# A change to a kernel

A Trainium2 kernel in raw Bass. Each change is traced through the code before it is run; then its result is given, and at the end why.

## The inputs

The reference program's inputs, by name, type and shape:

~~~text
r_dense_x: float32 [2048, 128]
ids: int32 [2048, 26]
tbl_0: float32 [12500, 128]
tbl_1: float32 [1250, 128]
tbl_2: float32 [12500, 128]
tbl_3: float32 [125000, 128]
tbl_4: float32 [12500, 128]
tbl_5: float32 [12500, 128]
tbl_6: float32 [1000, 128]
tbl_7: float32 [12500, 128]
tbl_8: float32 [1000, 128]
tbl_9: float32 [1250, 128]
tbl_10: float32 [12500, 128]
tbl_11: float32 [1000, 128]
tbl_12: float32 [1000, 128]
tbl_13: float32 [1000, 128]
tbl_14: float32 [1000, 128]
tbl_15: float32 [1250, 128]
tbl_16: float32 [1250, 128]
tbl_17: float32 [1250, 128]
tbl_18: float32 [1250, 128]
tbl_19: float32 [1250, 128]
tbl_20: float32 [1250, 128]
tbl_21: float32 [1000, 128]
tbl_22: float32 [1000, 128]
tbl_23: float32 [1250, 128]
tbl_24: float32 [1000, 128]
tbl_25: float32 [1000, 128]
W_top1: float32 [479, 512]
b_top1: float32 [512]
W_top2: float32 [512, 256]
b_top2: float32 [256]
W_top3: float32 [256, 1]
~~~

## The kernel

This version passes the check below.

~~~python
from contextlib import ExitStack
import numpy as np
import concourse.bass as bass
from concourse import mybir
from concourse.alu_op_type import AluOpType as ALU
ACT = mybir.ActivationFunctionType
F32 = mybir.dt.float32
F32R = mybir.dt.float32r
I32 = mybir.dt.int32
P = 128
B = 2048
D = 128
F = 26
TILES = B // P
CT = 2
CHUNKS = TILES // CT
CS = CT * P
Q = 32
QUADS = P // Q
ONE_HOT = [6, 8, 11, 12, 13, 14, 21, 22]
GATHERED = [f for f in range(F) if f not in ONE_HOT]
NO, NG = len(ONE_HOT), len(GATHERED)
ROWS = 1000
KT = 8
RP = ROWS // KT
DENSE = 26
ORDER = GATHERED + [DENSE] + ONE_HOT
NF = F + 1
NROW = NG + 1
GROUP = 4
GROUPS = [list(range(g, min(g + GROUP, NROW))) for g in range(0, NROW, GROUP)]
NGR = len(GROUPS)
GS = NF - 1
PK = (NF - 1) // 2
PAIRS = PK * NF
ZT = [(s, min(P, PAIRS - s)) for s in range(0, PAIRS, P)]
H1, H2 = 512, 256
T1, T2 = H1 // P, H2 // P
OH_RING = 16
UNITS = NO * KT
TR_USES = NO + CT * NGR
RAWS = 4
PARTS = 16
assert UNITS % OH_RING == 0 and PAIRS == NF * (NF - 1) // 2
def build(nc, t_, out):
    ctx = ExitStack()
    with ctx:
        def sb(name, shape, dt=F32):
            return ctx.enter_context(nc.sbuf_tensor(name, shape, dt))
        def pb(name, shape):
            return ctx.enter_context(nc.psum_tensor(name, shape, F32))
        def sem(name):
            return ctx.enter_context(nc.semaphore(name))
        gather_ids = [sb(f"gather_ids{t}", [P, F], I32) for t in range(CT)]
        rows = [sb(f"rows{t}", [P, NROW, D]) for t in range(CT)]
        xt = [sb(f"xt{t}", [P, P, NF]) for t in range(CT)]
        dense_t = [sb(f"dense_t{t}", [P, P]) for t in range(CT)]
        onehot_ids = sb("onehot_ids", [P, NO, CS], I32)
        ids_from = sb("ids_from", [P, NO, CS])
        onehot = sb("onehot", [P, OH_RING, CS], F32R)
        raw = [sb(f"raw{i}", [P, KT, D]) for i in range(RAWS)]
        table = sb("table", [P, NO, 2, KT, D], F32R)
        first_i = sb("first_i", [P, 1], I32)
        first = sb("first", [P, 1])
        ident = sb("ident", [P, P])
        lower = sb("lower", [P, PK, PK])
        zs = sb("zs", [P, GS, Q])
        packed = sb("packed", [P, PK, NF])
        zt = sb("zt", [P, len(ZT), P])
        h1 = sb("h1", [P, T1, P])
        h2 = sb("h2", [P, T2, P])
        w1 = sb("w1", [P, len(ZT) + 1, H1])
        w2 = sb("w2", [P, T1, H2])
        cols = sb("cols", [P, T1 + T2 + T2])
        y = sb("y", [P, TILES])
        ps_tr = [pb(f"ps_tr{i}", [P, 512]) for i in range(2)]
        ps_gram = [pb(f"ps_gram{t}", [P, Q, Q]) for t in range(CT)]
        ps_zt = pb("ps_zt", [P, 512])
        ps_mlp = pb("ps_mlp", [P, 512])
        ps_y = ps_zt[:, len(ZT) * P:len(ZT) * P + 1]
        s_gids = [sem(f"s_gids{t}") for t in range(CT)]
        s_oids = sem("s_oids")
        s_from = sem("s_from")
        s_dense = [sem(f"s_dense{t}") for t in range(CT)]
        s_rows = [[sem(f"s_rows{t}_{g}") for g in range(NGR)] for t in range(CT)]
        s_raw = [sem(f"s_raw{i}") for i in range(RAWS)]
        s_w = sem("s_w")
        s_cols = sem("s_cols")
        s_out = sem("s_out")
        s_ident = sem("s_ident")
        s_const = sem("s_const")
        s_first = sem("s_first")
        s_high = sem("s_high")
        s_low = sem("s_low")
        s_unit = sem("s_unit")
        s_unit_used = sem("s_unit_used")
        s_tr = sem("s_tr")
        s_evac = sem("s_evac")
        s_gram = sem("s_gram")
        s_zero = sem("s_zero")
        s_zs = sem("s_zs")
        s_pack1 = sem("s_pack1")
        s_packed = sem("s_packed")
        s_ztps = sem("s_ztps")
        s_zt = sem("s_zt")
        s_h1ps = sem("s_h1ps")
        s_h1 = sem("s_h1")
        s_h2ps = sem("s_h2ps")
        s_h2 = sem("s_h2")
        s_yps = sem("s_yps")
        s_y = sem("s_y")
        s_carrier = {e: sem(f"s_carrier_{e}") for e in ("dve", "pool", "sp")}
        dense_v = t_["r_dense_x"].rearrange("(p t) d -> p t d", t=TILES)
        ids_v = t_["ids"].rearrange("(p t) f -> p t f", t=TILES)
        def use_of_table(c, j):
            return j if isinstance(c, int) and c == 0 else (c * TR_USES) + (NGR + j)
        def use_of_group(c, t, g):
            return NO + g if t == 0 else (c * TR_USES) + (NO + t * NGR + g)
        def table_bank(c, j):
            return ps_tr[use_of_table(0 if isinstance(c, int) and c == 0 else 2, j) % 2]
        def group_bank(t, g):
            return ps_tr[use_of_group(0, t, g) % 2]
        groups = [f"T{g}" for g in range(NGR)]
        rest = " ".join(groups[4:])
        AFTER_LOOKUP = f"Z T0 3 L1 T1 4 T2 L2 2 T3 L3 3 {rest} 4".split()
        AFTER_GRAM = f"2 T0 2 T1 3 Z 1 T2 2 L1 T3 3 L2 {rest} 2 L3 1".split()
        LAST = f"T0 T1 Z T2 L1 T3 L2 L3 {rest}".split()
        def schedule(t, mlp, turn):
            order = AFTER_GRAM if t else AFTER_LOOKUP
            return [w for w in order if w.isdigit() or (turn if w[0] == "T" else mlp)]
        def tile_of(c, t, what):
            if what[0] == "T":
                return c, t + 1, int(what[1:])
            return (c, t - 1) if t > 0 else (c - 1, CT - 1)
        def row_copies(c, t, g):
            return ((c + t // CT) + 1) * (16 * len([r for r in GROUPS[g] if r < NG]))
        block = ctx.enter_context(nc.Block())
        @block.sync
        def _(sp):
            def load_gather_ids(c, t):
                sp.dma_start(gather_ids[t][:, :], ids_v[:, bass.ds(c * CT + t, 1), :].rearrange("p o f -> p (o f)")
                             ).then_inc(s_gids[t], 16)
            def load_dense(c, t):
                sp.dma_start(rows[t][:, NG, :], dense_v[:, bass.ds(c * CT + t, 1), :].rearrange("p o d -> p (o d)")
                             ).then_inc(s_dense[t], 16)
            def load_onehot_ids(c):
                sp.dma_start(onehot_ids[:, :, :].rearrange("p a s -> p (a s)"),
                             t_["ids_onehot"][bass.ds(c, 1), :].to_broadcast([P, NO * CS])).then_inc(s_oids, 16)
            def ahead(c):
                for t in range(CT):
                    for g in range(NGR):
                        n = len([r for r in GROUPS[g] if r < NG])
                        if n:
                            sp.wait_ge(s_rows[t][g], (c + 1) * (16 * n))
                            sp.sem_inc(s_carrier["sp"], 1)
                    load_gather_ids(c + 1, t)
                    if t == 0:
                        sp.wait_ge(s_from, c + 1)
                        sp.sem_inc(s_carrier["sp"], 1)
                        load_onehot_ids(c + 1)
                    sp.wait_ge(s_tr, (c * CT + (t + 1)) * NGR)
                    sp.sem_inc(s_carrier["sp"], 1)
                    load_dense(c + 1, t)
            for t in range(CT):
                load_gather_ids(0, t)
            for j, f in enumerate(ONE_HOT):
                if j >= RAWS:
                    sp.wait_ge(s_low, j - RAWS + 1)
                sp.dma_start(raw[j % RAWS][0:RP, :, :], t_[f"tbl_{f}"].rearrange("(p k) d -> p k d", k=KT)
                             ).then_inc(s_raw[j % RAWS], 16)
                if j == 0:
                    load_onehot_ids(0)
                    sp.dma_start(cols[:, :], t_["cols"]).then_inc(s_cols, 16)
            for t in range(CT):
                load_dense(0, t)
            full = sum(n == P for _, n in ZT)
            sp.dma_start(w1[:, 0:full, :], t_["w1"][0:full * P, :].rearrange("(k p) n -> p k n", p=P)).then_inc(s_w, 16)
            sp.dma_start(w1[0:ZT[-1][1], full, :], t_["w1"][full * P:PAIRS, :]).then_inc(s_w, 16)
            sp.dma_start(w1[:, len(ZT), :], t_["w1"][PAIRS:PAIRS + D, :]).then_inc(s_w, 16)
            sp.dma_start(w2[:, :, :], t_["W_top2"].rearrange("(k p) n -> p k n", p=P)).then_inc(s_w, 16)
            ahead(0)
            with sp.Fori(1, CHUNKS - 1) as c:
                ahead(c)
            sp.wait_ge(s_y, TILES)
            sp.dma_start(out.rearrange("(p t) o -> p (t o)", t=TILES), y[:, :]).then_inc(s_out, 16)
            sp.wait_ge(s_out, 16)
        @block.gpsimd
        def _(pool):
            def gather(c):
                for t in range(CT):
                    pool.wait_ge(s_gids[t], (c + 1) * 16)
                    if not isinstance(c, int) or c > 0:
                        pool.wait_ge(s_tr, ((c - 1) * CT + (t + 1)) * NGR)
                    pool.sem_inc(s_carrier["pool"], 1)
                    for r, f in enumerate(GATHERED):
                        pool.indirect_dma_start(
                            rows[t][:, r, :], None, t_[f"tbl_{f}"],
                            bass.IndirectOffsetOnAxis(ap=gather_ids[t][:, f:f + 1], axis=0)
                        ).then_inc(s_rows[t][r // GROUP], 16)
            pool.iota(first_i[:, :], pattern=[[0, 1]], base=0, channel_multiplier=-KT).then_inc(s_const, 1)
            pool.memset(ident[:, :], 0.0).then_inc(s_ident, 1)
            pool.memset(lower[:, :, :], 1.0).then_inc(s_const, 1)
            pool.wait_ge(s_ident, 1)
            pool.affine_select(out=ident[:, :], in_=ident[:, :], compare_op=ALU.not_equal, fill=1.0,
                               base=0, pattern=[[-1, P]], channel_multiplier=1).then_inc(s_ident, 1)
            pool.wait_ge(s_const, 2)
            pool.affine_select(out=lower[:, :, :], in_=lower[:, :, :], compare_op=ALU.is_gt, fill=0.0,
                               base=1, pattern=[[1, PK], [-1, PK]], channel_multiplier=0).then_inc(s_const, 1)
            gather(0)
            with pool.Fori(1, CHUNKS) as c:
                gather(c)
        @block.vector
        def _(dve):
            def make_units(c, lo, hi):
                for u in range(lo, hi):
                    j, k = divmod(u, KT)
                    if not isinstance(c, int) or c > 0:
                        dve.wait_ge(s_unit_used, (c - 1) * UNITS + (UNITS + u - OH_RING + 1))
                    elif u >= OH_RING:
                        dve.wait_ge(s_unit_used, u - OH_RING + 1)
                    nc.vector.tensor_scalar(onehot[0:RP, u % OH_RING, :], ids_from[0:RP, j, :],
                                            float(k), None, ALU.is_equal).then_inc(s_unit, 1)
            def units_start(c):
                dve.wait_ge(s_from, c + 1)
                make_units(c, 0, OH_RING)
            def pack(c, t):
                dve.wait_ge(s_gram, c * CT + (t + 1))
                nc.vector.transpose(zs[:, :, :], ps_gram[t][:, :, 0:GS].rearrange("p s g -> p g s")).then_inc(s_zs, 1)
                dve.wait_ge(s_zs, c * CT + (t + 1))
                if t > 0 or not isinstance(c, int) or c > 0:
                    dve.wait_ge(s_ztps, c * CT + t)
                nc.vector.tensor_copy(packed[:, :, :], zs[:, GS - 1:GS - 1 - PK:-1, NF - 1::-1][:, :, 0:NF]
                                      ).then_inc(s_pack1, 1)
                dve.wait_ge(s_pack1, c * CT + (t + 1))
                dve.sem_inc(s_carrier["dve"], 1)
                nc.vector.copy_predicated(packed[:, :, 0:PK], lower[:, :, :].bitcast(I32), zs[:, 0:PK, 0:PK]
                                          ).then_inc(s_packed, 1)
            for t in range(CT):
                nc.vector.memset(ps_gram[t][:, :, :], 0.0).then_inc(s_zero, 1)
            dve.wait_ge(s_const, 1)
            nc.vector.tensor_copy(first[:, :], first_i[:, :]).then_inc(s_first, 1)
            for j in range(NO):
                dve.wait_ge(s_high, j + 1)
                nc.vector.tensor_tensor(table[0:RP, j, 1, :, :], raw[j % RAWS][0:RP, :, :],
                                        table[0:RP, j, 0, :, :].bitcast(F32), ALU.subtract).then_inc(s_low, 1)
                if j == 0:
                    dve.wait_ge(s_from, 1)
                make_units(0, j * KT, (j + 1) * KT)
            dve.wait_ge(s_const, 3)
            pack(0, 0)
            units_start(1)
            def chunk(c):
                pack(c - 1, CT - 1)
                make_units(c, OH_RING, UNITS)
                for t in range(CT - 1):
                    pack(c, t)
            with dve.Fori(1, CHUNKS - 1) as c:
                chunk(c)
                units_start(c + 1)
            chunk(CHUNKS - 1)
            pack(CHUNKS - 1, CT - 1)
        @block.scalar
        def _(act):
            def evac_table(c, j):
                act.wait_ge(s_unit_used, c * UNITS + (j + 1) * KT)
                if j == 0 and (not isinstance(c, int) or c > 0):
                    act.wait_ge(s_gram, c * CT)
                for t in range(CT):
                    i = nc.scalar.copy(xt[t][:, :, NROW + j], table_bank(c, j)[:, t * P:(t + 1) * P])
                i.then_inc(s_evac, 1)
            def evac_tables(c):
                for j in range(NO):
                    evac_table(c, j)
            def shift_ids(c):
                act.wait_ge(s_oids, (c + 1) * 16)
                if not isinstance(c, int) or c > 0:
                    act.wait_ge(s_unit, c * UNITS)
                nc.scalar.activation(ids_from[0:RP, :, :], onehot_ids[0:RP, :, :], ACT.Identity,
                                     bias=first[0:RP, :]).then_inc(s_from, 1)
            def evac_group(c, t, g):
                act.wait_ge(s_tr, (c * CT + t) * NGR + (g + 1))
                if g == 0 and (t >= CT or not isinstance(c, int) or c > 0):
                    act.wait_ge(s_gram, c * CT + (t - CT + 1))
                n, a = len(GROUPS[g]), GROUPS[g][0]
                bank, x = group_bank(t, g), xt[t % CT]
                if NG in GROUPS[g]:
                    k = GROUPS[g].index(NG)
                    nc.scalar.copy(dense_t[t % CT][:, :], bank[:, k * P:(k + 1) * P])
                nc.scalar.copy(x[:, :, a:a + n].rearrange("p s f -> p f s"),
                               bank[:, 0:n * P].rearrange("p (f s) -> p f s", f=n)).then_inc(s_evac, 1)
            def evac_zt(c, t):
                act.wait_ge(s_ztps, c * CT + (t + 1))
                full = sum(n == P for _, n in ZT)
                nc.scalar.copy(zt[:, 0:full, :].rearrange("p k s -> p (k s)"), ps_zt[:, 0:full * P])
                nc.scalar.copy(zt[0:ZT[-1][1], full, :], ps_zt[0:ZT[-1][1], full * P:(full + 1) * P]).then_inc(s_zt, 1)
            def relu1(c, t):
                act.wait_ge(s_h1ps, c * CT + (t + 1))
                for j in range(T1):
                    i = nc.scalar.activation(h1[:, j, :], ps_mlp[:, j * P:(j + 1) * P], ACT.Relu,
                                             bias=cols[:, j:j + 1])
                i.then_inc(s_h1, 1)
            def relu2(c, t):
                act.wait_ge(s_h2ps, c * CT + (t + 1))
                for j in range(T2):
                    i = nc.scalar.activation(h2[:, j, :], ps_mlp[:, j * P:(j + 1) * P], ACT.Relu,
                                             bias=cols[:, T1 + j:T1 + j + 1])
                i.then_inc(s_h2, 1)
            def keep_y(c, t):
                act.wait_ge(s_yps, c * CT + (t + 1))
                nc.scalar.copy(y[:, bass.ds(c * CT + t, 1)], ps_y).then_inc(s_y, 1)
            work = {"Z": evac_zt, "L1": relu1, "L2": relu2, "L3": keep_y, "T": evac_group}
            def do(c, t, what):
                work[what.rstrip("01234") if what[0] == "T" else what](*tile_of(c, t, what))
            def step(c, t, mlp=True, turn=True):
                for what in schedule(t, mlp, turn):
                    if not what.isdigit():
                        do(c, t, what)
            def high(j):
                act.wait_ge(s_raw[j % RAWS], 16 * (j // RAWS + 1))
                nc.scalar.copy(table[0:RP, j, 0, :, :], raw[j % RAWS][0:RP, :, :]).then_inc(s_high, 1)
            high(0)
            act.wait_ge(s_first, 1)
            shift_ids(0)
            for j in range(1, min(RAWS, NO)):
                high(j)
            act.wait_ge(s_cols, 16)
            for j in range(NO):
                evac_table(0, j)
                if j + RAWS < NO:
                    high(j + RAWS)
            for g in range(NGR):
                evac_group(0, 0, g)
            step(0, 0, mlp=False)
            shift_ids(1)
            step(0, 1)
            with act.Fori(1, CHUNKS - 1) as c:
                evac_tables(c)
                step(c, 0)
                shift_ids(c + 1)
                step(c, 1)
            evac_tables(CHUNKS - 1)
            step(CHUNKS - 1, 0, turn=False)
            for what in LAST:
                do(CHUNKS - 1, 0 if what[0] == "T" else 1, what)
            for what in ("Z", "L1", "L2", "L3"):
                work[what](CHUNKS - 1, CT - 1)
        @block.tensor
        def _(pe):
            def bank_free(use):
                if not isinstance(use, int) or use >= 2:
                    pe.wait_ge(s_evac, use - 1)
            def lookup(c):
                for j in range(NO):
                    bank_free(use_of_table(c, j))
                    for k in range(KT):
                        pe.wait_ge(s_unit, c * UNITS + (j * KT + k + 1))
                        if isinstance(c, int) and c == 0 and k == 0:
                            pe.wait_ge(s_low, j + 1)
                        for part in range(2):
                            i = nc.tensor.matmul(table_bank(c, j)[:, 0:CS], table[0:RP, j, part, k, :],
                                                 onehot[0:RP, (j * KT + k) % OH_RING, :],
                                                 start=(k == 0 and part == 0), stop=(k == KT - 1 and part == 1))
                        i.then_inc(s_unit_used, 1)
            def turn(c, t, g):
                bank_free(use_of_group(c, t, g))
                if any(r < NG for r in GROUPS[g]):
                    pe.wait_ge(s_rows[t % CT][g], row_copies(c, t, g))
                if NG in GROUPS[g]:
                    pe.wait_ge(s_dense[t % CT], ((c + t // CT) + 1) * 16)
                for k, r in enumerate(GROUPS[g]):
                    i = nc.tensor.transpose(group_bank(t, g)[:, k * P:(k + 1) * P], rows[t % CT][:, r, :], ident[:, :])
                i.then_inc(s_tr, 1)
            def gram(c, t, lo, hi):
                if lo == 0:
                    pe.wait_ge(s_evac, use_of_group(c, t + 1, 0))
                    if not isinstance(c, int) or c > 0:
                        pe.wait_ge(s_zs, (c - 1) * CT + (t + 1))
                    else:
                        pe.wait_ge(s_zero, CT)
                for s in range(lo, hi):
                    for q in range(QUADS):
                        i = nc.tensor.matmul(ps_gram[t][q * Q:q * Q + GS, s, 0:GS], xt[t][:, q * Q + s, 0:GS],
                                             xt[t][:, q * Q + s, 1:NF], start=True, stop=True)
                if hi == Q:
                    i.then_inc(s_gram, 1)
            def turn_pairs(c, t):
                pe.wait_ge(s_packed, c * CT + (t + 1))
                if t > 0 or not isinstance(c, int) or c > 0:
                    pe.wait_ge(s_y, c * CT + t)
                flat = packed[:, :, :].rearrange("p k i -> p (k i)")
                for k, (a, n) in enumerate(ZT):
                    i = nc.tensor.transpose(ps_zt[0:n, k * P:(k + 1) * P], flat[:, a:a + n], ident[:, :])
                i.then_inc(s_ztps, 1)
            def layer1(c, t):
                pe.wait_ge(s_zt, c * CT + (t + 1))
                if t > 0 or not isinstance(c, int) or c > 0:
                    pe.wait_ge(s_h2, c * CT + t)
                else:
                    pe.wait_ge(s_w, 16 * 4)
                for j in range(T1):
                    for k in range(len(ZT) + 1):
                        n = ZT[k][1] if k < len(ZT) else D
                        x = zt[0:n, k, :] if k < len(ZT) else dense_t[t][:, :]
                        i = nc.tensor.matmul(ps_mlp[:, j * P:(j + 1) * P], w1[0:n, k, j * P:(j + 1) * P], x,
                                             start=(k == 0), stop=(k == len(ZT)))
                i.then_inc(s_h1ps, 1)
            def layer2(c, t):
                pe.wait_ge(s_h1, c * CT + (t + 1))
                for j in range(T2):
                    for k in range(T1):
                        i = nc.tensor.matmul(ps_mlp[:, j * P:(j + 1) * P], w2[:, k, j * P:(j + 1) * P], h1[:, k, :],
                                             start=(k == 0), stop=(k == T1 - 1))
                i.then_inc(s_h2ps, 1)
            def layer3(c, t):
                pe.wait_ge(s_h2, c * CT + (t + 1))
                for k in range(T2):
                    i = nc.tensor.matmul(ps_y, h2[:, k, :], cols[:, T1 + T2 + k:T1 + T2 + k + 1],
                                         start=(k == 0), stop=(k == T2 - 1))
                i.then_inc(s_yps, 1)
            work = {"Z": turn_pairs, "L1": layer1, "L2": layer2, "L3": layer3, "T": turn}
            def do(c, t, what):
                work[what.rstrip("01234") if what[0] == "T" else what](*tile_of(c, t, what))
            def step(c, t, mlp=True, turn=True):
                done = 0
                for what in schedule(t, mlp, turn):
                    if what.isdigit():
                        gram(c, t, done, done + int(what) * (Q // PARTS))
                        done += int(what) * (Q // PARTS)
                    else:
                        do(c, t, what)
                assert done == Q
            pe.wait_ge(s_ident, 2)
            pe.wait_ge(s_cols, 16)
            lookup(0)
            for g in range(NGR):
                turn(0, 0, g)
            step(0, 0, mlp=False)
            step(0, 1)
            with pe.Fori(1, CHUNKS - 1) as c:
                lookup(c)
                step(c, 0)
                step(c, 1)
            lookup(CHUNKS - 1)
            step(CHUNKS - 1, 0, turn=False)
            for what in LAST:
                do(CHUNKS - 1, 0 if what[0] == "T" else 1, what)
            gram(CHUNKS - 1, 1, 0, Q)
            for what in ("Z", "L1", "L2", "L3"):
                work[what](CHUNKS - 1, CT - 1)
def pair_row(a, b):
    f, g = min(a, b), max(a, b)
    return f * NF - f * (f + 1) // 2 + (g - f - 1)
def kernel(**inputs):
    import concourse.bacc as bacc
    from concourse.bass_utils import run_bass_kernel_spmd
    nc = bacc.Bacc("TRN2", target_bir_lowering=False, num_devices=1)
    x = {name: np.ascontiguousarray(a) for name, a in inputs.items()}
    slots = [(i, k) if i < k else (NF - 1 - i, NF - k) for k in range(1, PK + 1) for i in range(NF)]
    perm = [pair_row(ORDER[f], ORDER[g]) for f, g in slots] + list(range(PAIRS, PAIRS + D))
    arrays = {name: x[name] for name in ["r_dense_x", "ids", "W_top2"] + [f"tbl_{f}" for f in range(F)]}
    arrays["w1"] = x["W_top1"][perm]
    arrays["cols"] = np.ascontiguousarray(np.concatenate(
        [x["b_top1"].reshape(T1, P), x["b_top2"].reshape(T2, P), x["W_top3"].reshape(T2, P)]).T)
    ids = x["ids"].reshape(P, CHUNKS, CT, F)[:, :, :, ONE_HOT]
    arrays["ids_onehot"] = np.ascontiguousarray(ids.transpose(1, 3, 2, 0)).reshape(CHUNKS, NO * CS)
    t_ = {n: nc.dram_tensor(f"in_{n}", a.shape, mybir.dt.from_np(a.dtype), kind="ExternalInput").ap()
          for n, a in arrays.items()}
    out = nc.dram_tensor("out_y", (B, 1), F32, kind="ExternalOutput").ap()
    build(nc, t_, out)
    r = run_bass_kernel_spmd(nc, [{f"in_{n}": a for n, a in arrays.items()}], core_ids=[0])
    return r.results[0]["out_y"]
~~~

## The check

Each version is built for the chip and then run in the instruction-level simulator with its race detector on. The run must end, and the outputs must be finite and agree with the reference within bounds. A version can fail by a data race, a semaphore race, a deadlock, NaN or inf, wrong values, a read of memory that it has not written, or a refusal by the build. The simulator fills memory that was never written with NaN and refuses most reads of bytes that still belong to an earlier tile. The race detector takes semaphore waits and drains, with what follows from them, as order. Queue order serves between TensorE's matmuls and transposes, except in the row-tile case below; on another engine it does not order a compute instruction's write after an earlier compute instruction's read, whatever the distance. It also counts as data races, when nothing orders them, two engines on one PSUM bank and 32-partition quadrant, reads included; two matmuls from different row tiles of one tiling mode into one bank and quadrant; and two Pool instructions in which different Q7 cores both read or both write the same 16 partitions, the cores being counted from each operand's start partition. A wait on an engine's compute instruction covers its earlier compute instructions. Most reads of SBUF or PSUM bytes last written under another tensor's name are refused, padding included.

## Change 1, to the kernel above

~~~diff
--- before.py
+++ after.py
@@ -39,8 +39,10 @@
 OH_RING = 16
 UNITS = NO * KT
 TR_USES = NO + CT * NGR
-RAWS = 4
-PARTS = 16
+RAWS = 3
+SETS = 2
+SS = P // SETS
+BLOCK = 64
 assert UNITS % OH_RING == 0 and PAIRS == NF * (NF - 1) // 2
 def build(nc, t_, out):
     ctx = ExitStack()
@@ -53,7 +55,7 @@
             return ctx.enter_context(nc.semaphore(name))
         gather_ids = [sb(f"gather_ids{t}", [P, F], I32) for t in range(CT)]
         rows = [sb(f"rows{t}", [P, NROW, D]) for t in range(CT)]
-        xt = [sb(f"xt{t}", [P, P, NF]) for t in range(CT)]
+        xt = [sb(f"xt{t}", [P, P * 2 * NF + Q - NF], F32R) for t in range(CT)]
         dense_t = [sb(f"dense_t{t}", [P, P]) for t in range(CT)]
         onehot_ids = sb("onehot_ids", [P, NO, CS], I32)
         ids_from = sb("ids_from", [P, NO, CS])
@@ -65,7 +67,8 @@
         ident = sb("ident", [P, P])
         lower = sb("lower", [P, PK, PK])
         zs = sb("zs", [P, GS, Q])
-        packed = sb("packed", [P, PK, NF])
+        packed = [sb(f"packed{u}", [P, PK, NF]) for u in range(SETS)]
+        join = sb("join", [P, SS])
         zt = sb("zt", [P, len(ZT), P])
         h1 = sb("h1", [P, T1, P])
         h2 = sb("h2", [P, T2, P])
@@ -74,7 +77,7 @@
         cols = sb("cols", [P, T1 + T2 + T2])
         y = sb("y", [P, TILES])
         ps_tr = [pb(f"ps_tr{i}", [P, 512]) for i in range(2)]
-        ps_gram = [pb(f"ps_gram{t}", [P, Q, Q]) for t in range(CT)]
+        ps_gram = pb("ps_gram", [P, Q, BLOCK])
         ps_zt = pb("ps_zt", [P, 512])
         ps_mlp = pb("ps_mlp", [P, 512])
         ps_y = ps_zt[:, len(ZT) * P:len(ZT) * P + 1]
@@ -96,6 +99,9 @@
         s_unit_used = sem("s_unit_used")
         s_tr = sem("s_tr")
         s_evac = sem("s_evac")
+        s_xlow = sem("s_xlow")
+        s_join = sem("s_join")
+        s_pad = sem("s_pad")
         s_gram = sem("s_gram")
         s_zero = sem("s_zero")
         s_zs = sem("s_zs")
@@ -110,6 +116,11 @@
         s_yps = sem("s_yps")
         s_y = sem("s_y")
         s_carrier = {e: sem(f"s_carrier_{e}") for e in ("dve", "pool", "sp")}
+        def xt_v(t):
+            return xt[t][:, 0:P * 2 * NF].rearrange("p (s h f) -> p s h f", h=2, f=NF)
+        def xt_group(t, g, part):
+            a, n = GROUPS[g][0], len(GROUPS[g])
+            return xt_v(t)[:, :, part, a:a + n].rearrange("p s f -> p f s")
         dense_v = t_["r_dense_x"].rearrange("(p t) d -> p t d", t=TILES)
         ids_v = t_["ids"].rearrange("(p t) f -> p t f", t=TILES)
         def use_of_table(c, j):
@@ -122,15 +133,18 @@
             return ps_tr[use_of_group(0, t, g) % 2]
         groups = [f"T{g}" for g in range(NGR)]
         rest = " ".join(groups[4:])
-        AFTER_LOOKUP = f"Z T0 3 L1 T1 4 T2 L2 2 T3 L3 3 {rest} 4".split()
-        AFTER_GRAM = f"2 T0 2 T1 3 Z 1 T2 2 L1 T3 3 L2 {rest} 2 L3 1".split()
+        AFTER_LOOKUP = f"Z T0 G0 L1 T1 G1 T2 L2 T3 {rest} L3".split()
+        AFTER_GRAM = f"G0 T0 Z T1 L1 T2 U G1 T3 L2 {rest} L3".split()
         LAST = f"T0 T1 Z T2 L1 T3 L2 L3 {rest}".split()
         def schedule(t, mlp, turn):
             order = AFTER_GRAM if t else AFTER_LOOKUP
-            return [w for w in order if w.isdigit() or (turn if w[0] == "T" else mlp)]
+            asked = {"T": turn, "U": turn, "G": True}
+            return [w for w in order if asked.get(w[0], mlp)]
         def tile_of(c, t, what):
-            if what[0] == "T":
-                return c, t + 1, int(what[1:])
+            if what[0] in "TG":
+                return c, t + (what[0] == "T"), int(what[1:])
+            if what == "U":
+                return c + 1,
             return (c, t - 1) if t > 0 else (c - 1, CT - 1)
         def row_copies(c, t, g):
             return ((c + t // CT) + 1) * (16 * len([r for r in GROUPS[g] if r < NG]))
@@ -223,22 +237,42 @@
             def units_start(c):
                 dve.wait_ge(s_from, c + 1)
                 make_units(c, 0, OH_RING)
-            def pack(c, t):
-                dve.wait_ge(s_gram, c * CT + (t + 1))
-                nc.vector.transpose(zs[:, :, :], ps_gram[t][:, :, 0:GS].rearrange("p s g -> p g s")).then_inc(s_zs, 1)
-                dve.wait_ge(s_zs, c * CT + (t + 1))
+            def pack(c, t, u):
+                n = (c * CT + t) * SETS
+                dve.wait_ge(s_gram, n + (u + 1))
+                for h in range(2):
+                    half = slice(h * BLOCK, (h + 1) * BLOCK)
+                    nc.vector.transpose(zs[half, :, :], ps_gram[half, :, h * GS:(h + 1) * GS].rearrange("p s g -> p g s")
+                                        ).then_inc(s_zs, 1)
+                dve.wait_ge(s_zs, (n + (u + 1)) * 2)
                 if t > 0 or not isinstance(c, int) or c > 0:
                     dve.wait_ge(s_ztps, c * CT + t)
-                nc.vector.tensor_copy(packed[:, :, :], zs[:, GS - 1:GS - 1 - PK:-1, NF - 1::-1][:, :, 0:NF]
+                nc.vector.tensor_copy(packed[u][:, :, :], zs[:, GS - 1:GS - 1 - PK:-1, NF - 1::-1][:, :, 0:NF]
                                       ).then_inc(s_pack1, 1)
-                dve.wait_ge(s_pack1, c * CT + (t + 1))
+                dve.wait_ge(s_pack1, n + (u + 1))
                 dve.sem_inc(s_carrier["dve"], 1)
-                nc.vector.copy_predicated(packed[:, :, 0:PK], lower[:, :, :].bitcast(I32), zs[:, 0:PK, 0:PK]
+                nc.vector.copy_predicated(packed[u][:, :, 0:PK], lower[:, :, :].bitcast(I32), zs[:, 0:PK, 0:PK]
                                           ).then_inc(s_packed, 1)
+            def low_group(c, t, g):
+                dve.wait_ge(s_evac, use_of_group(c, t, g) + 1)
+                n = len(GROUPS[g])
+                nc.vector.tensor_tensor(xt_group(t % CT, g, 1),
+                                        group_bank(t, g)[:, 0:n * P].rearrange("p (f s) -> p f s", f=n),
+                                        xt_group(t % CT, g, 0).bitcast(F32), ALU.subtract).then_inc(s_xlow, 1)
+            work = {"G": pack, "T": low_group, "U": units_start}
+            def step(c, t, turn=True):
+                for what in schedule(t, False, turn):
+                    work[what[0]](*tile_of(c, t, what))
             for t in range(CT):
-                nc.vector.memset(ps_gram[t][:, :, :], 0.0).then_inc(s_zero, 1)
+                nc.vector.memset(xt[t][:, P * 2 * NF:].bitcast(F32), 0.0).then_inc(s_pad, 1)
             dve.wait_ge(s_const, 1)
             nc.vector.tensor_copy(first[:, :], first_i[:, :]).then_inc(s_first, 1)
+            nc.vector.memset(join[:, :], 0.0).then_inc(s_join, 1)
+            dve.wait_ge(s_join, 1)
+            dve.wait_ge(s_ident, 2)
+            for q in range(QUADS):
+                lanes = slice(q * Q, (q + 1) * Q)
+                nc.vector.tensor_copy(join[lanes, q // 2:SS:2], ident[lanes, lanes]).then_inc(s_join, 1)
             for j in range(NO):
                 dve.wait_ge(s_high, j + 1)
                 nc.vector.tensor_tensor(table[0:RP, j, 1, :, :], raw[j % RAWS][0:RP, :, :],
@@ -246,27 +280,31 @@
                 if j == 0:
                     dve.wait_ge(s_from, 1)
                 make_units(0, j * KT, (j + 1) * KT)
-            dve.wait_ge(s_const, 3)
-            pack(0, 0)
-            units_start(1)
-            def chunk(c):
-                pack(c - 1, CT - 1)
+            for g in range(NGR):
+                low_group(0, 0, g)
+            step(0, 0)
+            step(0, 1)
+            with dve.Fori(1, CHUNKS - 1) as c:
                 make_units(c, OH_RING, UNITS)
-                for t in range(CT - 1):
-                    pack(c, t)
-            with dve.Fori(1, CHUNKS - 1) as c:
-                chunk(c)
-                units_start(c + 1)
-            chunk(CHUNKS - 1)
-            pack(CHUNKS - 1, CT - 1)
+                step(c, 0)
+                step(c, 1)
+            make_units(CHUNKS - 1, OH_RING, UNITS)
+            step(CHUNKS - 1, 0, turn=False)
+            for what in LAST:
+                if what[0] == "T":
+                    low_group(*tile_of(CHUNKS - 1, 0, what))
+            for u in range(SETS):
+                pack(CHUNKS - 1, CT - 1, u)
         @block.scalar
         def _(act):
             def evac_table(c, j):
                 act.wait_ge(s_unit_used, c * UNITS + (j + 1) * KT)
                 if j == 0 and (not isinstance(c, int) or c > 0):
-                    act.wait_ge(s_gram, c * CT)
+                    act.wait_ge(s_gram, c * CT * SETS)
                 for t in range(CT):
-                    i = nc.scalar.copy(xt[t][:, :, NROW + j], table_bank(c, j)[:, t * P:(t + 1) * P])
+                    for part in range(2):
+                        i = nc.scalar.copy(xt_v(t)[:, :, part, NROW + j],
+                                           table_bank(c, j)[:, part * CS + t * P:part * CS + (t + 1) * P])
                 i.then_inc(s_evac, 1)
             def evac_tables(c):
                 for j in range(NO):
@@ -280,13 +318,12 @@
             def evac_group(c, t, g):
                 act.wait_ge(s_tr, (c * CT + t) * NGR + (g + 1))
                 if g == 0 and (t >= CT or not isinstance(c, int) or c > 0):
-                    act.wait_ge(s_gram, c * CT + (t - CT + 1))
-                n, a = len(GROUPS[g]), GROUPS[g][0]
-                bank, x = group_bank(t, g), xt[t % CT]
+                    act.wait_ge(s_gram, (c * CT + (t - CT + 1)) * SETS)
+                n, bank = len(GROUPS[g]), group_bank(t, g)
                 if NG in GROUPS[g]:
                     k = GROUPS[g].index(NG)
                     nc.scalar.copy(dense_t[t % CT][:, :], bank[:, k * P:(k + 1) * P])
-                nc.scalar.copy(x[:, :, a:a + n].rearrange("p s f -> p f s"),
+                nc.scalar.copy(xt_group(t % CT, g, 0),
                                bank[:, 0:n * P].rearrange("p (f s) -> p f s", f=n)).then_inc(s_evac, 1)
             def evac_zt(c, t):
                 act.wait_ge(s_ztps, c * CT + (t + 1))
@@ -310,10 +347,10 @@
                 nc.scalar.copy(y[:, bass.ds(c * CT + t, 1)], ps_y).then_inc(s_y, 1)
             work = {"Z": evac_zt, "L1": relu1, "L2": relu2, "L3": keep_y, "T": evac_group}
             def do(c, t, what):
-                work[what.rstrip("01234") if what[0] == "T" else what](*tile_of(c, t, what))
+                work[what[0] if what[0] in "TG" else what](*tile_of(c, t, what))
             def step(c, t, mlp=True, turn=True):
                 for what in schedule(t, mlp, turn):
-                    if not what.isdigit():
+                    if what[0] not in "GU":
                         do(c, t, what)
             def high(j):
                 act.wait_ge(s_raw[j % RAWS], 16 * (j // RAWS + 1))
@@ -352,17 +389,22 @@
             def lookup(c):
                 for j in range(NO):
                     bank_free(use_of_table(c, j))
+                    if j < 2 and (not isinstance(c, int) or c > 0):
+                        pe.wait_ge(s_xlow, c * CT * NGR + (NGR - 1 + j))
                     for k in range(KT):
                         pe.wait_ge(s_unit, c * UNITS + (j * KT + k + 1))
                         if isinstance(c, int) and c == 0 and k == 0:
                             pe.wait_ge(s_low, j + 1)
                         for part in range(2):
-                            i = nc.tensor.matmul(table_bank(c, j)[:, 0:CS], table[0:RP, j, part, k, :],
-                                                 onehot[0:RP, (j * KT + k) % OH_RING, :],
-                                                 start=(k == 0 and part == 0), stop=(k == KT - 1 and part == 1))
+                            i = nc.tensor.matmul(table_bank(c, j)[:, part * CS:(part + 1) * CS],
+                                                 table[0:RP, j, part, k, :], onehot[0:RP, (j * KT + k) % OH_RING, :],
+                                                 start=(k == 0 and part == 0), stop=(k == KT - 1),
+                                                 skip_group_check=True)
                         i.then_inc(s_unit_used, 1)
             def turn(c, t, g):
                 bank_free(use_of_group(c, t, g))
+                if t > 0 or g >= 2:
+                    pe.wait_ge(s_xlow, (c * CT + t) * NGR + (g - 1))
                 if any(r < NG for r in GROUPS[g]):
                     pe.wait_ge(s_rows[t % CT][g], row_copies(c, t, g))
                 if NG in GROUPS[g]:
@@ -370,26 +412,34 @@
                 for k, r in enumerate(GROUPS[g]):
                     i = nc.tensor.transpose(group_bank(t, g)[:, k * P:(k + 1) * P], rows[t % CT][:, r, :], ident[:, :])
                 i.then_inc(s_tr, 1)
-            def gram(c, t, lo, hi):
-                if lo == 0:
-                    pe.wait_ge(s_evac, use_of_group(c, t + 1, 0))
-                    if not isinstance(c, int) or c > 0:
-                        pe.wait_ge(s_zs, (c - 1) * CT + (t + 1))
-                    else:
-                        pe.wait_ge(s_zero, CT)
-                for s in range(lo, hi):
-                    for q in range(QUADS):
-                        i = nc.tensor.matmul(ps_gram[t][q * Q:q * Q + GS, s, 0:GS], xt[t][:, q * Q + s, 0:GS],
-                                             xt[t][:, q * Q + s, 1:NF], start=True, stop=True)
-                if hi == Q:
-                    i.then_inc(s_gram, 1)
+            def gram(c, t, u):
+                n = (c * CT + t) * SETS
+                if u == 0:
+                    pe.wait_ge(s_xlow, (c * CT + (t + 1)) * NGR)
+                    if t == 0:
+                        pe.wait_ge(s_evac, use_of_group(c, 1, 0))
+                    if isinstance(c, int) and c == 0 and t == 0:
+                        pe.wait_ge(s_pad, CT)
+                if u > 0 or t > 0 or not isinstance(c, int) or c > 0:
+                    pe.wait_ge(s_zs, (n + u) * 2)
+                for k in range(SS // 2):
+                    s0 = u * SS + 2 * k
+                    both = bass.AP(tensor=xt[t], offset=s0 * 2 * NF, ap=[[P * 2 * NF + Q - NF, P], [NF, 4], [1, Q]])
+                    for part in range(2):
+                        i = nc.tensor.matmul(ps_gram[:, k, 0:2 * GS], both, xt_v(t)[:, s0:s0 + 2, part, 1:NF],
+                                             start=(part == 0), stop=(part == 1))
+                i.then_inc(s_gram, 1)
             def turn_pairs(c, t):
-                pe.wait_ge(s_packed, c * CT + (t + 1))
+                pe.wait_ge(s_packed, (c * CT + (t + 1)) * SETS)
                 if t > 0 or not isinstance(c, int) or c > 0:
                     pe.wait_ge(s_y, c * CT + t)
-                flat = packed[:, :, :].rearrange("p k i -> p (k i)")
-                for k, (a, n) in enumerate(ZT):
-                    i = nc.tensor.transpose(ps_zt[0:n, k * P:(k + 1) * P], flat[:, a:a + n], ident[:, :])
+                else:
+                    pe.wait_ge(s_join, 1 + QUADS)
+                for u in range(SETS):
+                    flat = packed[u][:, :, :].rearrange("p k i -> p (k i)")
+                    for k, (a, n) in enumerate(ZT):
+                        i = nc.tensor.matmul(ps_zt[0:n, k * P + u * SS:k * P + (u + 1) * SS], flat[:, a:a + n],
+                                             join[:, :], start=True, stop=True)
                 i.then_inc(s_ztps, 1)
             def layer1(c, t):
                 pe.wait_ge(s_zt, c * CT + (t + 1))
@@ -417,18 +467,13 @@
                     i = nc.tensor.matmul(ps_y, h2[:, k, :], cols[:, T1 + T2 + k:T1 + T2 + k + 1],
                                          start=(k == 0), stop=(k == T2 - 1))
                 i.then_inc(s_yps, 1)
-            work = {"Z": turn_pairs, "L1": layer1, "L2": layer2, "L3": layer3, "T": turn}
+            work = {"Z": turn_pairs, "L1": layer1, "L2": layer2, "L3": layer3, "T": turn, "G": gram}
             def do(c, t, what):
-                work[what.rstrip("01234") if what[0] == "T" else what](*tile_of(c, t, what))
+                work[what[0] if what[0] in "TG" else what](*tile_of(c, t, what))
             def step(c, t, mlp=True, turn=True):
-                done = 0
                 for what in schedule(t, mlp, turn):
-                    if what.isdigit():
-                        gram(c, t, done, done + int(what) * (Q // PARTS))
-                        done += int(what) * (Q // PARTS)
-                    else:
+                    if what != "U":
                         do(c, t, what)
-                assert done == Q
             pe.wait_ge(s_ident, 2)
             pe.wait_ge(s_cols, 16)
             lookup(0)
@@ -444,7 +489,8 @@
             step(CHUNKS - 1, 0, turn=False)
             for what in LAST:
                 do(CHUNKS - 1, 0 if what[0] == "T" else 1, what)
-            gram(CHUNKS - 1, 1, 0, Q)
+            for u in range(SETS):
+                gram(CHUNKS - 1, CT - 1, u)
             for what in ("Z", "L1", "L2", "L3"):
                 work[what](CHUNKS - 1, CT - 1)
 def pair_row(a, b):
~~~

### Trace

1. The diff, in order.
- Constants: `RAWS = 3`, `SETS = 2`, `SS = 64`, `BLOCK = 64`; `PARTS` is gone.
- Buffers: `xt` becomes F32R of 128*54+5 = 6917 elements; `packed` becomes two tiles; `join [P, 64]` is new; `ps_gram` is one `[P, 32, 64]` tensor.
- Semaphores: `s_xlow`, `s_join`, `s_pad` are new. Views `xt_v` and `xt_group` are new.
- Schedules: digits become `G0`, `G1`; `U` is added.
- Vector: `pack(c, t, u)`, `low_group`, `step`, pad memset, `join` building; `dve.wait_ge(s_const, 3)` goes.
- Scalar: `s_gram` counts scale by SETS; table copies handle two parts.
- Tensor: the lookup splits its parts over 2*256 columns; `turn` and `lookup` wait on `s_xlow`; `gram` takes sets; `turn_pairs` multiplies by `join`.

2. Space. PSUM: `ps_tr` 2 banks, `ps_gram` 32*64*4 = 8192 B = 4 banks, `ps_zt` 1, `ps_mlp` 1, so 8 of 8.
SBUF per partition in bytes: gather_ids 208, rows 19456, xt 55336, dense_t 1024, onehot_ids 8192, ids_from 8192, onehot 16384, raw 12288, table 65536, first_i and first 8, ident 512, lower 676, zs 3328, packed 2808, join 256, zt 1536, h1 2048, h2 1024, w1 8192, w2 4096, cols and y 96. The sum is 211196. The Trainium skill's SBUF page puts about 208 KiB as usable; about 1,600 B remain, and rounding each tensor to 32 B adds under 200 B. It fits, though closely.

3. `RAWS = 3`: does the ring hold? Slot j%3 is reloaded after `s_low >= j-2`, which follows the subtraction that read it, itself after `s_high`. Scalar runs high(0..2), then evac_table(0,0), then high(3). Vector needs high(3) only at j=3; table 0 by then has its units. No cycle.

4. The lookup's two groups share a bank: part 0 in columns 0..255, part 1 in 256..511. Only k=0 part=0 has `start`. The PSUM page says that clears the bank's bits, and part 1's first matmul then overwrites. Correct.

5. Gram layout. `both` reads 4 blocks of 32 columns at step 27: (s0 high), (s0 low), (s0+1 high), (s0+1 low). For s=127 low the run ends at 127*54+27+32 = 6917, the tensor's exact length; the five pad elements are zeroed before `s_pad`, which PE awaits at 2. The moving operand has 52 columns, inside a 64-column slot. `pack` takes columns 0..25 for partitions 0..63 and 26..51 for 64..127, matching samples s0 and s0+1. `join[lanes, q // 2:SS:2]` adds quadrants 0+1 into column 2k and 2+3 into 2k+1. The arithmetic fits.

6. Could `s_xlow` deadlock? PE's T2 needs low group 0 of that tile; Vector does T0, G0, T1, G1, T2 and each needs only PE work already issued. lookup(c) j=0 waits c*10+4, j=1 waits c*10+5; Vector finishes c*10+5 groups in step(c-1, 1). At (0,1), Vector's G0 waits `s_ztps >= 1`; PE reaches Z after G0 and T0, and Z needs `s_packed >= 2`, already given by tile 0. No cycle shows.

7. `xt` low halves: does `low_group` overwrite columns that a gram still reads? It waits for `s_evac` of its group, and evac_group g=0 waits `s_gram` of the tile that last used the buffer, with SETS in the count. Closed.

8. `zs` is still one buffer, now filled twice per tile. Is the second fill ordered after the first fill's readers? Take c=0, t=0. Set 0 on Vector: two transposes write `zs` (s_zs 2); wait; `tensor_copy` reads `zs`, incrementing `s_pack1`; wait `s_pack1 >= 1`; `copy_predicated(packed[u][:, :, 0:PK], ..., zs[:, 0:PK, 0:PK])` reads `zs`, incrementing `s_packed`. Then T1 (`low_group`, waits `s_evac`), then set 1: `dve.wait_ge(s_gram, n + (u + 1))` = 2 and transposes write all of `zs`.
The tensor_copy read is closed by `s_pack1`. The copy_predicated read is reported only by `s_packed`, or by a later Vector instruction's increment.

9. Follow every path into that second transpose.
- `s_gram >= 2` comes from PE's G1. G1 waits `s_zs >= 2` only, from transposes that precede copy_predicated.
- PE before G1 in AFTER_LOOKUP: Z, T0, G0, L1, T1. `turn_pairs`, the sole waiter on `s_packed`, is absent in this first step; in later chunks Z awaits the previous tile's count. T1 waits `s_xlow >= 5`, satisfied by tile 0's groups, before set 0.
- Vector's T1 waits `s_evac`, from Scalar after PE's T1; that path holds nothing after copy_predicated. Its own increment, `s_xlow` 7, is not awaited before G1.
So no semaphore orders the copy_predicated read before the transposes' write; only Vector queue order does. The check says queue order on such an engine does not order a write after an earlier read, whatever the distance.

10. Did the earlier code have the same hole? There the next transposes waited on `s_gram` of the next tile, and PE ran Z, which awaits `s_packed`, before that increment (Z leads AFTER_LOOKUP; in AFTER_GRAM it precedes the last digit). The split into sets removed that link between sets. At t=1 the link is missing too: PE's Z before G1 awaits the previous tile's count.

11. The removed `dve.wait_ge(s_const, 3)`. `lower`'s affine_select raises `s_const` to 3 and no instruction now awaits 3. copy_predicated reads `lower`. `s_ident >= 2` covers only an earlier Pool instruction. An indirect path runs through the gathers issued later on Pool and `s_rows`; whether a DMA's completion covers an earlier Pool compute instruction is doubtful: the GPSIMD page says consecutive Pool instructions are no barrier between cores. A second possible race, first met in pack(0, 0, 0).

12. Weighing. The build seems to admit the kernel; the tight space sum and the F32 pad memset into an F32R tensor are the remaining build risks. Values come out consistent. The unordered write of `zs` after copy_predicated's read occurs in every tile on every schedule, starting with the first; the `lower` read adds a second, less certain one. The forecast is a data race.

Verdict before the run: it fails with a data race (chance of passing: 7 in 100).

### Result

The version was refused by the build.

~~~text
AssertionError: matmul: the stationary operand (lhsT) lowers to [[6917, 128], [27, 4], [1, 32]], which must be a [K, M] pattern with exactly one free dimension (got 3 dims including the partition dim); slice or rearrange lhsT so its free dims merge (the compiler back end: "RHS AP can only have one free dimension")
  line 482, in _: step(0, 0, mlp=False)
  line 476, in step: do(c, t, what)
  line 472, in do: work[what[0] if what[0] in "TG" else what](*tile_of(c, t, what))
  line 429, in gram: i = nc.tensor.matmul(ps_gram[:, k, 0:2 * GS], both, xt_v(t)[:, s0:s0 + 2, part, 1:NF],
~~~

## Trying a fix

The message says that `both` lowers to [[6917, 128], [27, 4], [1, 32]]. Its four 32-column blocks start every `NF` = 27 elements, so they overlap and cannot merge into the one free dimension that a stationary operand must have. The new `bass.AP` in `gram` set this off. The repair has to keep the 128 columns and the 32-partition blocks that `pack` transposes. A block pitch of `Q` = 32 makes the operand one plain slice. Splitting it by quadrant would give up the wide F32R matmul. The pitch adds 10200 bytes per partition, which shorter `onehot` and `raw` rings pay for. Separately, steps 8 to 11 found missing waits on `s_packed` and `s_const`, behind this refusal; both are supplied.

~~~diff
--- before.py
+++ after.py
@@ -37,8 +37,8 @@
 H1, H2 = 512, 256
 T1, T2 = H1 // P, H2 // P
-OH_RING = 16
+OH_RING = 8
 UNITS = NO * KT
 TR_USES = NO + CT * NGR
-RAWS = 3
+RAWS = 2
 SETS = 2
 SS = P // SETS
@@ -56,5 +56,5 @@
         gather_ids = [sb(f"gather_ids{t}", [P, F], I32) for t in range(CT)]
         rows = [sb(f"rows{t}", [P, NROW, D]) for t in range(CT)]
-        xt = [sb(f"xt{t}", [P, P * 2 * NF + Q - NF], F32R) for t in range(CT)]
+        xt = [sb(f"xt{t}", [P, P * 2 * Q], F32R) for t in range(CT)]
         dense_t = [sb(f"dense_t{t}", [P, P]) for t in range(CT)]
         onehot_ids = sb("onehot_ids", [P, NO, CS], I32)
@@ -118,5 +118,5 @@
         s_carrier = {e: sem(f"s_carrier_{e}") for e in ("dve", "pool", "sp")}
         def xt_v(t):
-            return xt[t][:, 0:P * 2 * NF].rearrange("p (s h f) -> p s h f", h=2, f=NF)
+            return xt[t][:, :].rearrange("p (s h f) -> p s h f", h=2, f=Q)
         def xt_group(t, g, part):
             a, n = GROUPS[g][0], len(GROUPS[g])
@@ -254,4 +254,5 @@
                 nc.vector.copy_predicated(packed[u][:, :, 0:PK], lower[:, :, :].bitcast(I32), zs[:, 0:PK, 0:PK]
                                           ).then_inc(s_packed, 1)
+                dve.wait_ge(s_packed, n + (u + 1))
             def low_group(c, t, g):
                 dve.wait_ge(s_evac, use_of_group(c, t, g) + 1)
@@ -265,5 +266,5 @@
                     work[what[0]](*tile_of(c, t, what))
             for t in range(CT):
-                nc.vector.memset(xt[t][:, P * 2 * NF:].bitcast(F32), 0.0).then_inc(s_pad, 1)
+                nc.vector.memset(xt_v(t)[:, :, :, NF:Q].bitcast(F32), 0.0).then_inc(s_pad, 1)
             dve.wait_ge(s_const, 1)
             nc.vector.tensor_copy(first[:, :], first_i[:, :]).then_inc(s_first, 1)
@@ -281,4 +282,5 @@
                     dve.wait_ge(s_from, 1)
                 make_units(0, j * KT, (j + 1) * KT)
+            dve.wait_ge(s_const, 3)
             for g in range(NGR):
                 low_group(0, 0, g)
@@ -425,5 +427,5 @@
                 for k in range(SS // 2):
                     s0 = u * SS + 2 * k
-                    both = bass.AP(tensor=xt[t], offset=s0 * 2 * NF, ap=[[P * 2 * NF + Q - NF, P], [NF, 4], [1, Q]])
+                    both = xt[t][:, s0 * 2 * Q:(s0 * 2 + 4) * Q]
                     for part in range(2):
                         i = nc.tensor.matmul(ps_gram[:, k, 0:2 * GS], both, xt_v(t)[:, s0:s0 + 2, part, 1:NF],
~~~

The last slice ends at 252*32+128 = 8192, the new length of `xt`, and every block's columns 27 to 31 are zeroed before `s_pad`. The byte sum becomes 211196+10200-12288 = 209108, below about 212,800. The shorter rings keep their parametric waits and show no cycle. The wait on `s_packed` orders the `zs` reuse, and the one on `s_const` the `lower` read. Remaining risks are the F32 memset of F32R bytes and an operand rule met only later in the build. Chance of passing: 72 in 100.

The patched version passed the check.

The run confirms that the build accepts the padded layout and that the shorter rings fit and finish; the patched version was not run on a chip. The patch cures the fault and keeps the wide F32R matmul. It gives up half the `onehot` ring and one more `raw` buffer. The `s_packed` and `s_const` waits were not tested alone, so neither is proven necessary. The `s_packed` wait could also stand before `pack`'s first transpose.

## Why change 1 failed

The rule comes from the compiler back end, which the message quotes: a stationary operand has one free dimension, so every outer step must equal the inner step times its count. Before the change no merge was needed, because `xt[t][:, q * Q + s, 0:GS]` took a single run from one sample, and each quadrant had a matmul of its own. The moving operand may keep two free dimensions, and the build accepts it so.

On a chip. The build refuses this version, so no program exists and nothing reaches a chip.

The trace in hindsight. Step 5 went wrong. It read `both` as "4 blocks of 32 columns at step 27", checked its extent and ended "The arithmetic fits", without asking whether a stationary operand may carry two free dims. Step 12 then assumed "The build seems to admit the kernel".

The `zs` race of steps 8 and 9 was not run. It holds on paper at t=0, but step 10's "At t=1 the link is missing too" is false wherever the turns run between the sets: PE's T2, before G1, waits `s_xlow` for a `low_group` that follows set 0's `copy_predicated` on Vector. So step 12's "every tile" is false as well. The back-to-back sets of the last tile do lack the link.

The patched version leaves neither question open: it adds `dve.wait_ge(s_packed, n + (u + 1))` after `copy_predicated`, and restores `dve.wait_ge(s_const, 3)`, whose removal step 11 rightly noticed.

To carry over. When a change hand-builds a matmul's stationary operand, check that its free dims merge into one, each outer step equalling the inner step times count, before checking extent or order.
